# Table warm-up activations, chunk-interleaved Mamba front end on ScalarE, VectorE and TensorE, and a flattened expert GELU loop with a new TensorE order

A Trainium2 kernel in raw Bass, reviewed for correctness before it was run.

## The reference

~~~python
import numpy as np
import jax
import jax.numpy as jnp
def _softmax(x, axis=-1):
    return jax.nn.softmax(x, axis=axis)
def _gelu(x):
    return jax.nn.gelu(x, approximate=True)
def _silu(x):
    return jax.nn.silu(x)
def _sigmoid(x):
    return jax.nn.sigmoid(x)
def _layernorm(x, axis=-1, eps=1e-05):
    m = jnp.mean(x, axis=axis, keepdims=True)
    v = jnp.var(x, axis=axis, keepdims=True)
    return (x - m) / jnp.sqrt(v + eps)
def _scatter_add(tgt, idx, src, axis=0):
    return tgt.at[idx].add(src)
def _segment_sum(src, seg, n):
    return jax.ops.segment_sum(src, seg, n)
kernel_name = 'mk_sandwich_d1_jaxref_r8_37ff7d'
def setup_inputs(seed: int=0):
    np.random.seed(seed)
    _w = jnp.asarray
    def _L0_attn_setup():
        import jax, jax.numpy as jnp
        import numpy as np
        D_MODEL, D_INNER, D_STATE, D_CONV, DT_RANK = (128, 256, 16, 4, 64)
        B, T = (2, 256)
        def rmsnorm(x):
            eps = jnp.asarray(jnp.finfo(x.dtype).eps, x.dtype)
            return x * jax.lax.rsqrt(jnp.mean(jnp.square(x), axis=-1, keepdims=True) + eps)
        def silu(x):
            return x * jax.nn.sigmoid(x)
        def mamba(xn, in_proj_w, conv_w, conv_b, x_proj_w, dt_proj_w, dt_proj_b, A_log, D, out_proj_w):
            b, t, _ = xn.shape
            xz = jnp.einsum('btd,ed->bte', xn, in_proj_w)
            x_in, z = jnp.split(xz, 2, axis=-1)
            x_pad = jnp.pad(x_in, ((0, 0), (D_CONV - 1, 0), (0, 0)))
            x_conv = sum((conv_w[:, k] * x_pad[:, k:k + t, :] for k in range(D_CONV))) + conv_b
            x_conv = silu(x_conv)
            x_dbl = jnp.einsum('bte,fe->btf', x_conv, x_proj_w)
            dt_low = x_dbl[..., :DT_RANK]
            B_ssm = x_dbl[..., DT_RANK:DT_RANK + D_STATE]
            C_ssm = x_dbl[..., DT_RANK + D_STATE:]
            dt = jax.nn.softplus(jnp.einsum('btr,er->bte', dt_low, dt_proj_w) + dt_proj_b)
            A = -jnp.exp(A_log)
            def step(h, inp):
                dt_t, B_t, C_t, u_t = inp
                dA = jnp.exp(dt_t[..., None] * A)
                h = h * dA + (dt_t * u_t)[..., None] * B_t[:, None, :]
                y = jnp.einsum('bes,bs->be', h, C_t)
                return (h, y)
            tm = lambda a: jnp.swapaxes(a, 0, 1)
            h0 = jnp.zeros((b, D_INNER, D_STATE), xn.dtype)
            _, ys = jax.lax.scan(step, h0, (tm(dt), tm(B_ssm), tm(C_ssm), tm(x_conv)))
            y = tm(ys) + x_conv * D
            y = y * silu(z)
            return jnp.einsum('bte,de->btd', y, out_proj_w)
        key = jax.random.key(seed)
        ks = jax.random.split(key, 12)
        s = 0.02
        A_log = jnp.log(jnp.broadcast_to(jnp.arange(1, D_STATE + 1, dtype=jnp.float32), (D_INNER, D_STATE)))
        return {'x': jax.random.normal(ks[0], (B, T, D_MODEL), jnp.float32), 'in_proj_w': jax.random.normal(ks[1], (2 * D_INNER, D_MODEL), jnp.float32) * s, 'conv_w': jax.random.normal(ks[2], (D_INNER, D_CONV), jnp.float32) * 0.2, 'conv_b': jax.random.normal(ks[3], (D_INNER,), jnp.float32) * s, 'x_proj_w': jax.random.normal(ks[4], (DT_RANK + 2 * D_STATE, D_INNER), jnp.float32) * s, 'dt_proj_w': jax.random.normal(ks[5], (D_INNER, DT_RANK), jnp.float32) * 0.1, 'dt_proj_b': jax.random.normal(ks[6], (D_INNER,), jnp.float32) * 0.1 - 4.0, 'A_log': A_log, 'D': jax.random.normal(ks[7], (D_INNER,), jnp.float32) * s, 'out_proj_w': jax.random.normal(ks[8], (D_MODEL, D_INNER), jnp.float32) * s, 'c_fc_w': jax.random.normal(ks[9], (2 * D_MODEL, D_MODEL), jnp.float32) * s, 'c_proj_w': jax.random.normal(ks[10], (D_MODEL, 2 * D_MODEL), jnp.float32) * s}
    _L0_attn_in = _L0_attn_setup()
    def _L0_ffn_setup():
        import jax, jax.numpy as jnp
        import numpy as np
        CAPACITY_FACTOR = 1.0
        key = jax.random.key(seed)
        ks = jax.random.split(key, 5)
        B, S, D, E, F = (2, 256, 128, 8, 512)
        x = jax.random.normal(ks[0], (B, S, D), dtype=jnp.float32)
        Ws = jax.random.normal(ks[1], (D, E), dtype=jnp.float32) * (1.0 / np.sqrt(D))
        bs = jnp.zeros((E,), dtype=jnp.float32)
        W1 = jax.random.normal(ks[2], (E, D, F), dtype=jnp.float32) * (1.0 / np.sqrt(D))
        b1 = jnp.zeros((E, F), dtype=jnp.float32)
        W2 = jax.random.normal(ks[3], (E, F, D), dtype=jnp.float32) * (1.0 / np.sqrt(F))
        b2 = jnp.zeros((E, D), dtype=jnp.float32)
        return {'x': x, 'Ws': Ws, 'bs': bs, 'W1': W1, 'b1': b1, 'W2': W2, 'b2': b2}
    _L0_ffn_in = _L0_ffn_setup()
    _d = {'L0_attn_x': _L0_attn_in['x'], 'L0_attn_in_proj_w': _L0_attn_in['in_proj_w'], 'L0_attn_conv_w': _L0_attn_in['conv_w'], 'L0_attn_conv_b': _L0_attn_in['conv_b'], 'L0_attn_x_proj_w': _L0_attn_in['x_proj_w'], 'L0_attn_dt_proj_w': _L0_attn_in['dt_proj_w'], 'L0_attn_dt_proj_b': _L0_attn_in['dt_proj_b'], 'L0_attn_A_log': _L0_attn_in['A_log'], 'L0_attn_D': _L0_attn_in['D'], 'L0_attn_out_proj_w': _L0_attn_in['out_proj_w'], 'L0_attn_c_fc_w': _L0_attn_in['c_fc_w'], 'L0_attn_c_proj_w': _L0_attn_in['c_proj_w'], 'L0_ffn_Ws': _L0_ffn_in['Ws'], 'L0_ffn_bs': _L0_ffn_in['bs'], 'L0_ffn_W1': _L0_ffn_in['W1'], 'L0_ffn_b1': _L0_ffn_in['b1'], 'L0_ffn_W2': _L0_ffn_in['W2'], 'L0_ffn_b2': _L0_ffn_in['b2']}
    _x0 = _d['L0_attn_x']
    _d['L0_attn_x'] = jax.random.normal(jax.random.fold_in(jax.random.key(seed), 1), (2, 1024, 128), dtype=_x0.dtype)
    del _x0
    return _d
def reference(L0_attn_x, L0_attn_in_proj_w, L0_attn_conv_w, L0_attn_conv_b, L0_attn_x_proj_w, L0_attn_dt_proj_w, L0_attn_dt_proj_b, L0_attn_A_log, L0_attn_D, L0_attn_out_proj_w, L0_attn_c_fc_w, L0_attn_c_proj_w, L0_ffn_Ws, L0_ffn_bs, L0_ffn_W1, L0_ffn_b1, L0_ffn_W2, L0_ffn_b2):
    def _L0_attn_ref(x, in_proj_w, conv_w, conv_b, x_proj_w, dt_proj_w, dt_proj_b, A_log, D, out_proj_w, c_fc_w, c_proj_w):
        import jax, jax.numpy as jnp
        import numpy as np
        D_MODEL, D_INNER, D_STATE, D_CONV, DT_RANK = (128, 256, 16, 4, 64)
        B, T = (2, 256)
        def rmsnorm(x):
            eps = jnp.asarray(jnp.finfo(x.dtype).eps, x.dtype)
            return x * jax.lax.rsqrt(jnp.mean(jnp.square(x), axis=-1, keepdims=True) + eps)
        def silu(x):
            return x * jax.nn.sigmoid(x)
        def mamba(xn, in_proj_w, conv_w, conv_b, x_proj_w, dt_proj_w, dt_proj_b, A_log, D, out_proj_w):
            b, t, _ = xn.shape
            xz = jnp.einsum('btd,ed->bte', xn, in_proj_w)
            x_in, z = jnp.split(xz, 2, axis=-1)
            x_pad = jnp.pad(x_in, ((0, 0), (D_CONV - 1, 0), (0, 0)))
            x_conv = sum((conv_w[:, k] * x_pad[:, k:k + t, :] for k in range(D_CONV))) + conv_b
            x_conv = silu(x_conv)
            x_dbl = jnp.einsum('bte,fe->btf', x_conv, x_proj_w)
            dt_low = x_dbl[..., :DT_RANK]
            B_ssm = x_dbl[..., DT_RANK:DT_RANK + D_STATE]
            C_ssm = x_dbl[..., DT_RANK + D_STATE:]
            dt = jax.nn.softplus(jnp.einsum('btr,er->bte', dt_low, dt_proj_w) + dt_proj_b)
            A = -jnp.exp(A_log)
            def step(h, inp):
                dt_t, B_t, C_t, u_t = inp
                dA = jnp.exp(dt_t[..., None] * A)
                h = h * dA + (dt_t * u_t)[..., None] * B_t[:, None, :]
                y = jnp.einsum('bes,bs->be', h, C_t)
                return (h, y)
            tm = lambda a: jnp.swapaxes(a, 0, 1)
            h0 = jnp.zeros((b, D_INNER, D_STATE), xn.dtype)
            _, ys = jax.lax.scan(step, h0, (tm(dt), tm(B_ssm), tm(C_ssm), tm(x_conv)))
            y = tm(ys) + x_conv * D
            y = y * silu(z)
            return jnp.einsum('bte,de->btd', y, out_proj_w)
        x = x + mamba(rmsnorm(x), in_proj_w, conv_w, conv_b, x_proj_w, dt_proj_w, dt_proj_b, A_log, D, out_proj_w)
        h = rmsnorm(x)
        h = jnp.square(jax.nn.relu(jnp.einsum('btd,ed->bte', h, c_fc_w)))
        x = x + jnp.einsum('bte,de->btd', h, c_proj_w)
        return x
    def _L0_ffn_ref(x, Ws, bs, W1, b1, W2, b2):
        import jax, jax.numpy as jnp
        import numpy as np
        CAPACITY_FACTOR = 1.0
        B, S, D = x.shape
        E = Ws.shape[1]
        N = B * S
        k = int(CAPACITY_FACTOR * N / E)
        xf = x.reshape(N, D)
        route_prob = jax.nn.softmax(xf @ Ws + bs, axis=-1).T
        route_vals, routes = jax.lax.top_k(route_prob, k)
        xin = xf[routes]
        h = jax.nn.gelu(jnp.einsum('ekd,edf->ekf', xin, W1) + b1[:, None, :])
        out = jnp.einsum('ekf,efd->ekd', h, W2) + b2[:, None, :]
        out = out * route_vals[..., None]
        final = jnp.zeros((N, D), dtype=x.dtype).at[routes.reshape(-1)].add(out.reshape(-1, D))
        return final.reshape(B, S, D)
    x = L0_attn_x
    x = x + _layernorm(_L0_attn_ref(_layernorm(x, axis=-1), L0_attn_in_proj_w, L0_attn_conv_w, L0_attn_conv_b, L0_attn_x_proj_w, L0_attn_dt_proj_w, L0_attn_dt_proj_b, L0_attn_A_log, L0_attn_D, L0_attn_out_proj_w, L0_attn_c_fc_w, L0_attn_c_proj_w), axis=-1)
    x = x + _layernorm(_L0_ffn_ref(_layernorm(x, axis=-1), L0_ffn_Ws, L0_ffn_bs, L0_ffn_W1, L0_ffn_b1, L0_ffn_W2, L0_ffn_b2), axis=-1)
    return x
_drawn_inputs = setup_inputs
def setup_inputs(seed=0):
    import zlib
    import numpy as np
    out = dict(_drawn_inputs(seed))
    spreads = {'L0_ffn_bs': (0.0, 0.1), 'L0_ffn_b1': (0.0, 0.1), 'L0_ffn_b2': (0.0, 0.1)}
    factors = {'L0_attn_in_proj_w': 8.0,
     'L0_attn_conv_w': 6.706,
     'L0_attn_conv_b': 8.0,
     'L0_attn_x_proj_w': 8.0,
     'L0_attn_dt_proj_w': 8.0,
     'L0_attn_dt_proj_b': 8.0,
     'L0_attn_A_log': 8.0,
     'L0_attn_D': 200.0,
     'L0_attn_out_proj_w': 8.0,
     'L0_attn_c_fc_w': 64.0,
     'L0_attn_c_proj_w': 64.0}
    for name, (base, spread) in spreads.items():
        noise = np.random.default_rng([zlib.crc32(name.encode()), seed]).standard_normal(out[name].shape)
        drawn = base * np.exp(spread * noise) if base else spread * noise
        out[name] = jnp.asarray(drawn.astype(out[name].dtype))
    for name, factor in factors.items():
        out[name] = (out[name] * factor).astype(out[name].dtype)
    return out
~~~

## The kernel before

This version passed the check below.

Parts that the change does not touch are left out, as marked.

~~~python
from contextlib import ExitStack
import concourse.bass as bass
from concourse import mybir
ALU = mybir.AluOpType
ACT = mybir.ActivationFunctionType
F32 = mybir.dt.float32
BF16 = mybir.dt.bfloat16
I32 = mybir.dt.int32
AX_X = mybir.AxisListType.X
LN_EPS = 1e-05
RMS_EPS = 2.0 ** -23
ONE_BITS = 30
def sandwich_kernel(nc, x, in_w_t, conv_w, conv_b, xp_w_t, dt_w_t, dt_b, a_log, d_skip, out_w_t,
                    fc_w_t, pr_w_t, ws, bs, w1, b1, w2, b2, out):
    B, T, DM = x.shape
    DI = conv_w.shape[0]
    NS = a_log.shape[1]
    TAPS = conv_w.shape[1]
    R = dt_w_t.shape[0]
    E, _, F = w1.shape
    P = 128
    N = B * T
    NT = N // P
    TB = T // P
    CH = 512
    HC = T // CH
    CT = CH // P
    H = DI // P
    XR = R + 2 * NS
    LO = 16
    KSEL = N // E
    SH = KSEL // P
    HI = KSEL // LO
    LOW_HI = P // LO
    FK = F // P
    FH = fc_w_t.shape[1] // P
    RING = 4
    XP = 4
    STEP_BITS = 3
    NTHR = 2 ** STEP_BITS - 1
    ROUNDS = ONE_BITS // STEP_BITS
    CLEARED = 48
    NC = B * HC
    TAILS = 3
    NLOADS = 14
    assert E * HI == P and DM == P and H == 2 and HC == 2 and TB == 8 and E * NT == P and SH == 2 and FH == 2 and 2 * NC == 8
    assert NS % RING == 0 and ROUNDS * STEP_BITS == ONE_BITS
    bc_dram = nc.dram_tensor("bc_rows", (B, 2, NS, T), F32, kind="Internal").ap()
    ROW = DM + E
    xb_dram = nc.dram_tensor("ffn_in_rows", (N, ROW), F32, kind="Internal").ap()
    fin_dram = nc.dram_tensor("ffn_sum_rows", (N, DM), F32, kind="Internal").ap()
    with ExitStack() as ctx:
        def sb(name, shape, dt=F32):
            return ctx.enter_context(nc.sbuf_tensor(name, shape, dt))
        def sem(name):
            return ctx.enter_context(nc.semaphore(name))
# ... lines 57 to 65 left out
        b2r = sb("b2r", [P, E, DM])
        NB1 = E * FK
        vrows = sb("vrows", [NB1 + 6, P])
        vcol = sb("vcol", [P, NB1 + 6])
        alog = sb("alog", [P, H, NS])
        aexp = sb("aexp", [P, H, NS])
# ... lines 72 to 75 left out
        ones_b = sb("ones_b", [P, P], BF16)
        earlier = sb("earlier_token", [P, P], BF16)
        iota_p = sb("iota_p", [P, 1], I32)
        iota_pf = sb("iota_pf", [P, 1])
        iota_n = sb("iota_n", [P, 2 * LO], I32)
        iota_b = sb("iota_b", [P, 2 * LO], BF16)
        grp = sb("grp", [P, 3], I32)
        grpf = sb("grpf", [P, 3])
        of_expert = sb("of_expert", [P, E])
        of_slot8 = sb("of_slot8", [P, LOW_HI])
        of_half = sb("of_half", [P, E, SH])
        fresh = sb("fresh", [P, E, NT])
        jrow = sb("jrow", [P, NTHR + 1], I32)
        jbits = sb("jbits", [P, ROUNDS, NTHR + 1], I32)
        zero = sb("zero", [P, P])
        X = sb("X", [P, NT, DM])
        XA = sb("XA", [P, NT, DM])
        LG = sb("LG", [P, E, NT])
        XC = sb("XC", [P, B, H, T])
        SZ = sb("SZ", [P, B, H, T])
        DT = sb("DT", [P, B, H, T])
        DU = sb("DU", [P, B, H, T])
        DA = sb("DA", [P, 2, H, T])
        DB = sb("DB", [P, RING, H, T])
        BC = sb("BC", [P, RING, 2, T])
        bst = sb("bst", [P, NC, CT, 6])
        mv = sb("mv", [P, NC, CT, 2])
        vv = sb("vv", [P, NC, 2, CT])
        rs = sb("rs", [P, NC, 2, CT])
        DAf = DA[:, :, :, :].rearrange("p r h t -> p (r h t)")
        DBf = DB[:, :, :, :].rearrange("p r h t -> p (r h t)")
        BCf = BC[:, :, :, :].rearrange("p r w t -> p (r w t)")
        def lent(ring, at, *dims):
            n = 1
            for d in dims:
# ... lines 111 to 113 left out
            v = ring[:, at:at + n]
            return v.rearrange(f"p ({names}) -> p {names}", **kw) if len(dims) > 1 else v
        NX = H * (TAPS - 1 + T)
        xin = lent(BCf, 0, B, H, TAPS - 1 + T)
        xn = lent(BCf, B * NX, NC, CT, DM)
        xnT = lent(DAf, 0, NC, CH)
        dbl = lent(DAf, NC * CH, NC, CH)
        tmp1 = [lent(DBf, (2 * b) * H * T, HC, H, CH) for b in range(B)]
        tmp2 = [lent(DBf, (2 * b + 1) * H * T, HC, H, CH) for b in range(B)]
        x2 = lent(DBf, 0, NC, CT, DM)
        hn = lent(DBf, 2048, NC, CT, DM)
        hnT = lent(DBf, 4096, NC, CH)
        xbT = lent(DBf, 6144, NC, CH)
        rel = lent(BCf, 0, NC, FH, CH)
        xb = lent(BCf, 4096, NC, CT, DM)
        sq = lent(BCf, 6144, NC, CT, DM)
# ... lines 130 to 135 left out
        PT = sb("PT", [P, NT, E])
# ... lines 137 to 173 left out
        PS = ctx.enter_context(nc.psum_tensor("PS", [P, 8, CH], F32))
# ... lines 175 to 206 left out
        @block.sync
        def _(sp):
            for c in range(NC):
                ts = slice(c * CT, (c + 1) * CT)
# ... lines 211 to 244 left out
            for c in range(NC):
                sp.wait_ge(s_xb, c + 1)
                sp.dma_start(xb_dram.rearrange("(t p) d -> p t d", p=P)[:, c * CT:(c + 1) * CT, 0:DM],
                             xb[:, c, :, :]).then_inc(s_xw, 16)
            def load_expert(e):
                sp.dma_start(w1s[:, e % XP, :], w1[e, :, :]).then_inc(s_wl[e % XP], 16)
                sp.dma_start(w2s[:, e % XP, :, :], w2[e, :, :].rearrange("(k p) d -> p k d", p=P)
                             ).then_inc(s_wl[e % XP], 16)
            for e in range(XP):
                load_expert(e)
            sp.wait_ge(s_pt, 1)
            sp.dma_start(xb_dram.rearrange("(t p) d -> p t d", p=P)[:, :, DM:ROW], PT[:, :, :]).then_inc(s_pw, 16)
            for e in range(XP, E):
                sp.wait_ge(s_o2, 2 + e - XP + 1)
                load_expert(e)
            sp.wait_ge(s_sc, CLEARED + 32 * E)
# ... lines 261 to 267 left out
        @block.gpsimd
        def _(pool):
            pool.sem_inc(s_dB, RING)
            pool.memset(zero[:, :], 0.0)
# ... lines 272 to 276 left out
            pool.memset(fresh[:, :, :], 1.0)
            pool.drain().then_inc(s_const, 1)
            pool.affine_select(out=ident[:, :], in_=ident[:, :], compare_op=ALU.not_equal, fill=1.0, base=0,
                               pattern=[[-1, P]], channel_multiplier=1).then_inc(s_id, 1)
# ... lines 281 to 285 left out
            pool.iota(jrow[:, :], pattern=[[1, NTHR + 1]], base=0, channel_multiplier=0)
            pool.drain().then_inc(s_const, 1)
            for c in range(NC):
                pool.wait_ge(s_mv, c + 1)
# ... lines 290 to 295 left out
            for t in range(0, NT, 6):
                n = min(6, NT - t)
                pool.dma_start(fin_dram.rearrange("(t p) d -> p t d", p=P)[:, t:t + n, :],
                               zero[:, :].unsqueeze(1).broadcast_to([P, n, DM])).then_inc(s_sc, 16)
            for c in range(TAILS):
                b, hc = divmod(c, HC)
# ... lines 302 to 304 left out
                pool.drain()
                pool.wait_ge(s_ex, c + 1)
                pool.tensor_tensor(tmp1[b][:, hc, :, :], tmp1[b][:, hc, :, :], tmp2[b][:, hc, :, :], ALU.add).then_inc(s_sp, 1)
            pool.wait_ge(s_du, HC)
            for b in range(B):
                with pool.Fori(0, NS // RING) as it:
                    s = it * RING
                    for i in range(RING):
                        if i == 2:
                            pool.wait_ge(s_du, NC)
                        pool.wait_ge(s_bc[i], s * (16 // RING) + (b * (NS // RING) * 16 + 16))
                        pool.wait_ge(s_y, s + (b * NS + i + 1))
# ... lines 317 to 331 left out
            pool.tensor_copy(PT[:, :, :], LG[:, :, :].rearrange("p e t -> p t e")).then_inc(s_pt, 1)
            def gather(e):
                for j in range(SH):
                    pool.indirect_dma_start(
                        out=xi[e % XP][:, j, :], out_offset=None, in_=xb_dram[:, :],
                        in_offset=bass.IndirectOffsetOnAxis(ap=idx[:, e, j:j + 1], axis=0)).then_inc(s_gt[e % XP], 16)
            def scatter(e):
                pool.wait_ge(s_os, 2 + e + 1)
                pool.wait_ge(s_sc, CLEARED + e * 32)
                for j in range(SH):
                    pool.indirect_dma_start(
                        out=fin_dram[:, :], out_offset=bass.IndirectOffsetOnAxis(ap=idx[:, e, j:j + 1], axis=0),
                        in_=ost[e % 2][:, j, :], in_offset=None, compute_op=ALU.add).then_inc(s_sc, 16)
            pool.wait_ge(s_xw, 16 * NC)
            pool.wait_ge(s_sc, CLEARED)
            pool.wait_ge(s_pw, 16)
            pool.wait_ge(s_idx, 1)
            for e in range(XP):
                gather(e)
            for e in range(E):
                scatter(e)
                if e + XP < E:
                    pool.wait_ge(s_gt[e % XP], 32)
                    gather(e + XP)
            for c in range(NT // CT):
                pool.wait_ge(s_st5, c + 1)
                pool.tensor_scalar(vv5[:, c, :], mv5[:, c, :, 1], LN_EPS, None, ALU.add).then_inc(s_v5, 1)
                pool.wait_ge(s_v5, c + 1)
                pool.tensor_tensor(rs5[:, c, :], vv5[:, c, :], expn[:, 0:CT], ALU.pow).then_inc(s_r5, 1)
        @block.scalar
        def _(act):
            act.sem_inc(s_xit, 2)
            act.sem_inc(s_ge, 2)
            for c in range(NC):
                act.wait_ge(s_xtp, c + 1)
                act.copy(xnT[:, c, :], PS[:, 2 * c, :]).then_inc(s_xt, 1)
            for c in range(NC):
                b, hc = divmod(c, HC)
                act.wait_ge(s_xip, c + 1)
                act.copy(xin[:, b, :, TAPS - 1 + hc * CH:TAPS - 1 + (hc + 1) * CH],
                         PS[:, 2 * c:2 * c + 2, :]).then_inc(s_xi, 1)
            act.wait_ge(s_vc, 1)
            for c in range(NC):
                b, hc = divmod(c, HC)
                n = slice(hc * CH, (hc + 1) * CH)
                act.wait_ge(s_zp, c + 1)
                act.activation(SZ[:, b, :, n], PS[:, 2 * c:2 * c + 2, :], ACT.Silu).then_inc(s_z, 1)
            for c in range(NC):
                b, hc = divmod(c, HC)
                n = slice(hc * CH, (hc + 1) * CH)
                act.wait_ge(s_cv, c + 1)
                for h in range(H):
                    last = act.activation(XC[:, b, h, n], tmp2[b][:, hc, h, :], ACT.Silu, bias=convb[:, h:h + 1])
                last.then_inc(s_xc, 1)
            for c in range(NC):
                act.wait_ge(s_dbp, c + 1)
                act.copy(dbl[0:XR, c, :], PS[0:XR, 2 * c, :]).then_inc(s_db, 1)
            act.activation(aexp[:, :, :], alog[:, :, :], ACT.Exp).then_inc(s_ae, 1)
            for b in range(B):
                for hc in range(HC):
                    act.wait_ge(s_dtp, b * HC + hc + 1)
                    for h in range(H):
                        last = act.activation(tmp2[b][:, hc, h, :], PS[:, 2 * (b * HC + hc) + h, :], ACT.Abs,
                                              bias=dtb[:, h:h + 1])
                    last.then_inc(s_ab, 1)
                for hc in range(HC):
                    n = slice(hc * CH, (hc + 1) * CH)
                    act.wait_ge(s_ab, b * HC + hc + 1)
                    act.activation(DU[:, b, :, n], tmp2[b][:, hc, :, :], ACT.Exp, scale=-1.0).then_inc(s_eu, 1)
                for hc in range(HC):
                    n = slice(hc * CH, (hc + 1) * CH)
                    act.wait_ge(s_eu, b * HC + hc + 1)
                    act.activation(tmp2[b][:, hc, :, :], DU[:, b, :, n], ACT.Ln, bias=1.0).then_inc(s_ex, 1)
            act.wait_ge(s_an, 1)
            act.wait_ge(s_bw, 16 * NC)
            act.wait_ge(s_du, HC)
            for b in range(B):
                with act.Fori(0, NS // RING) as it:
                    s = it * RING
                    for i in range(RING):
                        act.wait_ge(s_h, s + (b * NS + i + 1))
                        for h in range(H):
                            last = act.activation(DA[:, i % 2, h, :], DT[:, b, h, :], ACT.Exp,
                                                  scale=aneg[:, h, bass.ds(s + i, 1)])
                        last.then_inc(s_dA, 1)
            for c in range(NC):
                act.wait_ge(s_x2, c + 1)
                for j in range(CT):
                    last = act.activation(sq[:, c, j, :], x2[:, c, j, :], ACT.Square, scale=float(DM) ** -0.5,
                                          accum_out=ssq[:, c, j:j + 1])
                last.then_inc(s_sq, 1)
            for c in range(NC):
                act.wait_ge(s_htp, c + 1)
                act.copy(hnT[:, c, :], PS[:, 2 * c + 1, :]).then_inc(s_ht, 1)
            for c in range(NC):
                act.wait_ge(s_fp, c + 1)
                act.activation(rel[:, c, :, :], PS[:, 2 * c:2 * c + 2, :], ACT.Relu).then_inc(s_re, 1)
            for c in range(NC):
                act.wait_ge(s_xbp, c + 1)
                act.copy(xbT[:, c, :], PS[:, 2 * c + 1, :]).then_inc(s_xbt, 1)
            act.wait_ge(s_sub, 1)
            act.activation(LG[:, :, :], LG[:, :, :], ACT.Exp).then_inc(s_pe, 1)
            with act.Fori(0, E // XP) as it:
                e = it * XP
                def take_turned(u):
                    act.wait_ge(s_xtu, e + (u + 1))
                    act.copy(xiT[u % 2][:, :], PS[:, 2 + u % 2, 0:KSEL]).then_inc(s_xit, 1)
                def gelu(u):
                    act.wait_ge(s_hp, e + (u + 1))
                    act.wait_ge(s_o2, e + (u + 1))
                    for k in range(FK):
                        last = act.activation(hT[u % 2][:, k, :],
                                              PS[:, 4 + 2 * (u % 2) + k // 2, (k % 2) * KSEL:(k % 2 + 1) * KSEL],
                                              ACT.Gelu_apprx_tanh, bias=vcol[:, bass.ds(e * FK + (u * FK + k), 1)])
                    last.then_inc(s_ge, 1)
                take_turned(0)
                take_turned(1)
                gelu(0)
                take_turned(2)
                gelu(1)
                take_turned(3)
                gelu(2)
                gelu(3)
            for c in range(NC5):
                act.wait_ge(s_nb, c + 1)
                act.wait_ge(s_r5, c + 1)
                for j in range(CT):
                    last = act.activation(fin[:, c, j, :], fin[:, c, j, :], ACT.Identity, scale=rs5[:, c, j:j + 1],
                                          bias=nb5[:, c, j:j + 1])
                last.then_inc(s_nm, 1)
        @block.vector
        def _(dve):
            dve.sem_inc(s_g, RING)
            dve.sem_inc(s_h, 2)
            dve.sem_inc(s_os, 2)
            dve.wait_ge(s_const, 2)
            dve.tensor_copy(iota_b[:, :], iota_n[:, :])
            dve.tensor_copy(iota_pf[:, :], iota_p[:, :])
# ... lines 470 to 476 left out
            for dst, n, col in ((of_expert[:, :], E, 0), (of_slot8[:, :], LOW_HI, 1),
                                (of_half[:, :, :].rearrange("p e j -> p (e j)"), E * SH, 2)):
                dve.tensor_scalar(dst, iota_n[:, 0:n], grpf[:, col:col + 1], None, ALU.is_equal)
            def layer_stats(rows, c, done):
                for j in range(CT):
                    dve.bn_stats(bst[:, c, j, :], rows(j))
# ... lines 483 to 495 left out
            dve.wait_ge(s_vt, 1)
            dve.tensor_copy(vcol[:, :], PS[:, 7, 0:NB1 + 6]).then_inc(s_vc, 1)
            dve.wait_ge(s_vc, 1)
            for h in range(H):
                last = dve.tensor_scalar(diagd[:, h, :], ident[:, :], dcol[:, h:h + 1], None, ALU.mult)
            last.then_inc(s_dd, 1)
            dve.wait_ge(s_w, 16 * NLOADS)
            for c in range(NC):
                b, hc = divmod(c, HC)
                dve.wait_ge(s_xi, c + 1)
                for k in range(TAPS):
                    for h in range(H):
                        shifted = xin[:, b, h, hc * CH + k:hc * CH + k + CH]
                        if k == 0:
                            last = dve.tensor_scalar(tmp2[b][:, hc, h, :], shifted, convw[:, h, 0:1], None, ALU.mult)
                        else:
                            last = dve.scalar_tensor_tensor(tmp2[b][:, hc, h, :], shifted, convw[:, h, k:k + 1],
                                                            tmp2[b][:, hc, h, :], ALU.mult, ALU.add)
                    if k < TAPS - 1:
                        dve.drain()
                last.then_inc(s_cv, 1)
            for t in range(NT):
                c, j = divmod(t, CT)
                dve.tensor_scalar(XA[:, t, :], X[:, t, :], mv[:, c, j, 0:1], rs[:, c, 0, j:j + 1], ALU.subtract, ALU.mult)
            def parts(c):
                b, hc = divmod(c, HC)
                n = slice(hc * CH, (hc + 1) * CH)
                dve.wait_ge(s_ab, c + 1)
                for h in range(H):
                    last = dve.tensor_scalar(DT[:, b, h, n], PS[:, 2 * c + h, :], dtb[:, h:h + 1], 0.0, ALU.add, ALU.max)
                last.then_inc(s_vm, 1)
            def log_argument(c):
                b, hc = divmod(c, HC)
                dve.wait_ge(s_eu, c + 1)
                dve.tensor_scalar(tmp1[b][:, hc, :, :], DU[:, b, :, hc * CH:(hc + 1) * CH], 1.0, -1.0,
                                  ALU.add, ALU.add).then_inc(s_e1, 1)
            parts(0)
            parts(1)
            log_argument(0)
            parts(2)
            log_argument(1)
            parts(3)
            dve.wait_ge(s_ae, 1)
            dve.tensor_scalar(aneg[:, :, :], aexp[:, :, :], -1.0, None, ALU.mult).then_inc(s_an, 1)
            log_argument(2)
            log_argument(3)
            for c in range(NC):
                b, hc = divmod(c, HC)
                n = slice(hc * CH, (hc + 1) * CH)
                tail = tmp1[b][:, hc, :, :]
                if c < TAILS:
                    dve.wait_ge(s_sp, c + 1)
                else:
                    dve.tensor_tensor(tail, DU[:, b, :, n], tail, ALU.subtract)
                    dve.wait_ge(s_ex, c + 1)
                    dve.drain()
                    dve.tensor_tensor(tail, tail, tmp2[b][:, hc, :, :], ALU.add)
                    dve.drain()
                dve.tensor_tensor(tail, tail, DU[:, b, :, n], ALU.min)
                dve.drain()
                dve.tensor_tensor(DT[:, b, :, n], DT[:, b, :, n], tail, ALU.add)
                dve.drain()
                dve.tensor_tensor(DU[:, b, :, n], DT[:, b, :, n], XC[:, b, :, n], ALU.mult).then_inc(s_du, 1)
            for b in range(B):
                with dve.Fori(0, NS // RING) as it:
                    s = it * RING
                    for i in range(RING):
                        dve.wait_ge(s_dA, s + (b * NS + i + 1))
                        dve.wait_ge(s_dB, s + (b * NS + i + 1 + RING))
                        for h in range(H):
                            last = dve.tensor_tensor_scan(DB[:, i, h, :], DA[:, i % 2, h, :], DB[:, i, h, :], 0.0,
                                                          ALU.mult, ALU.add)
                        last.then_inc(s_h, 1)
                        dve.wait_ge(s_h, s + (b * NS + i + 3))
                        dve.tensor_tensor(DB[:, i, :, :], DB[:, i, :, :],
                                          BC[:, i, 1, :].unsqueeze(1).broadcast_to([P, H, T]), ALU.mult
                                          ).then_inc(s_g, 1)
            for c in range(NC):
                b, hc = divmod(c, HC)
                n = slice(hc * CH, (hc + 1) * CH)
                dve.wait_ge(s_y, (b + 1) * NS + RING)
                dve.tensor_tensor(SZ[:, b, :, n], PS[:, 2 * c:2 * c + 2, :], SZ[:, b, :, n], ALU.mult).then_inc(s_yg, 1)
            for c in range(NC):
                ts = slice(c * CT, (c + 1) * CT)
                dve.wait_ge(s_op, c + 1)
                dve.tensor_tensor(x2[:, c, :, :], XA[:, ts, :],
                                  PS[:, 2 * c, :].rearrange("p (t d) -> p t d", t=CT), ALU.add).then_inc(s_x2, 1)
            for c in range(NC):
                dve.wait_ge(s_r2, c + 1)
                for j in range(CT):
                    last = dve.tensor_scalar(hn[:, c, j, :], x2[:, c, j, :], rs2[:, c, j:j + 1], None, ALU.mult)
                last.then_inc(s_hn, 1)
            for c in range(NC):
                dve.wait_ge(s_re, c + 1)
                dve.tensor_tensor(rel[:, c, :, :], PS[:, 2 * c:2 * c + 2, :], rel[:, c, :, :], ALU.mult).then_inc(s_hd, 1)
            for c in range(NC):
                dve.wait_ge(s_pp, c + 1)
                dve.tensor_tensor(x2[:, c, :, :], x2[:, c, :, :],
                                  PS[:, 2 * c, :].rearrange("p (t d) -> p t d", t=CT), ALU.add)
                dve.drain()
                layer_stats(lambda j: x2[:, c, j, :], c, s_st3)
# ... lines 597 to 621 left out
            dve.tensor_tensor(LG[:, :, :], LG[:, :, :], mx[:, :].unsqueeze(1).broadcast_to([P, E, NT]),
                              ALU.subtract).then_inc(s_sub, 1)
            dve.memset(base[:, :], 0)
            dve.wait_ge(s_pe, 1)
# ... lines 626 to 629 left out
            dve.tensor_tensor(LG[:, :, :], LG[:, :, :], rsm[:, :].unsqueeze(1).broadcast_to([P, E, NT]),
                              ALU.mult).then_inc(s_pr, 1)
            with dve.Fori(0, ROUNDS // 2) as it:
                for i in range(2):
                    r = it * 2 + i
                    dve.tensor_tensor(thr[:, :, :], jbits[:, r, :].unsqueeze(2).broadcast_to([P, NTHR + 1, E]),
                                      base[:, :].unsqueeze(1).broadcast_to([P, NTHR + 1, E]),
                                      ALU.bitwise_or).then_inc(s_th, 1)
                    dve.wait_ge(s_th, it * 6 + (3 * i + 1))
                    dve.tensor_tensor(reach[:, :, :, :],
                                      LG[:, :, :].rearrange("p e t -> p t e").unsqueeze(2).broadcast_to([P, NT, NTHR, E]),
# ... lines 641 to 643 left out
                    dve.scalar_tensor_tensor(thr[:, 1:, :].bitcast(F32),
                                             PS[:, 7, 0:NTHR * E].rearrange("p (j e) -> p j e", e=E), KSEL - 0.5,
                                             thr[:, 1:, :].bitcast(F32), ALU.is_ge, ALU.mult).then_inc(s_th, 1)
                    dve.wait_ge(s_th, it * 6 + (3 * i + 2))
                    dve.tensor_reduce(base[:, :].bitcast(F32), thr[:, :, :].bitcast(F32).rearrange("p j e -> p e j"), AX_X,
                                      ALU.max).then_inc(s_th, 1)
                    dve.wait_ge(s_th, it * 6 + (3 * i + 3))
            kth = base[:, :].bitcast(F32).unsqueeze(2).broadcast_to([P, E, NT])
            dve.tensor_tensor(ge[:, 0, :, :], LG[:, :, :], kth, ALU.is_gt)
            dve.tensor_tensor(ge[:, 1, :, :], LG[:, :, :], kth, ALU.is_equal).then_inc(s_rw, 1)
            flat = lambda a: a.rearrange("p e t -> p (e t)")
            def ranks(tile_totals, among_tile):
                dve.tensor_copy(tot[:, :, :], tile_totals)
                dve.drain()
# ... lines 658 to 673 left out
            dve.drain()
            dve.tensor_tensor(sel[:, :, :], rank[:, :, :], ge[:, 0, :, :], ALU.add).then_inc(s_rw, 1)
            dve.wait_ge(s_rt, 2)
            ranks(et(PS[:, 5, 0:P]), et(PS[:, 5, P:2 * P]))
# ... lines 678 to 694 left out
            dve.tensor_tensor(ohv[:, :, 1, :, :].rearrange("p t e l -> p t (e l)"),
                              ohl[:, :, :, :].rearrange("p t e l -> p t (e l)"),
                              iota_b[:, 0:NT].unsqueeze(2).broadcast_to([P, NT, E * LO]), ALU.mult).then_inc(s_oh, 1)
            dve.wait_ge(s_dp, 1)
            dve.tensor_tensor(dm[:, :, :, :].rearrange("p v e l -> p v e l"),
# ... lines 700 to 706 left out
            dve.tensor_tensor(spread[:, :, :], tok[:, :].unsqueeze(1).broadcast_to([P, LOW_HI, LO]),
                              of_slot8[:, :].unsqueeze(2).broadcast_to([P, LOW_HI, LO]), ALU.mult).then_inc(s_spd, 1)
            dve.wait_ge(s_ixp, 1)
            dve.tensor_copy(idx[:, :, :].rearrange("p e j -> p (e j)"), PS[:, 3, 0:E * SH]).then_inc(s_idx, 1)
            with dve.Fori(0, E // XP) as it:
                e = it * XP
                for u in range(XP):
                    dve.wait_ge(s_o2, e + (u + 3))
                    dve.wait_ge(s_sc, e * 32 + (u * 32 + CLEARED - 32))
                    dve.tensor_tensor(ost[u % 2][:, :, :], PS[:, u % 2, 0:SH * DM].rearrange("p (j d) -> p j d", j=SH),
# ... lines 717 to 730 left out
            for c in range(NC5):
                dve.wait_ge(s_r5, c + 1)
                dve.scalar_tensor_tensor(nb5[:, c, :], mv5[:, c, :, 0], -1.0, rs5[:, c, :], ALU.mult, ALU.mult).then_inc(s_nb, 1)
            for c in range(NC5):
                dve.wait_ge(s_nm, c + 1)
                dve.tensor_tensor(res[:, c, :, :], fin[:, c, :, :], XA[:, c * CT:(c + 1) * CT, :], ALU.add).then_inc(s_res, 1)
        @block.tensor
        def _(pe):
            pe.sem_inc(s_y, RING)
            pe.sem_inc(s_o2, 2)
            pe.wait_ge(s_id, 1)
            for c in range(NC):
                pe.wait_ge(s_xn, c + 1)
                for j in range(CT):
                    last = pe.transpose(PS[:, 2 * c, j * P:(j + 1) * P], xn[:, c, j, :], ident[:, :])
                last.then_inc(s_xtp, 1)
            pe.wait_ge(s_w, 16 * NLOADS)
            pe.transpose(PS[:, 7, 0:NB1 + 6], vrows[:, :], ident[0:NB1 + 6, 0:NB1 + 6]).then_inc(s_vt, 1)
            pe.wait_ge(s_wi, 16)
            for c in range(NC):
                pe.wait_ge(s_xt, c + 1)
                if c == NC - 1:
                    pe.wait_ge(s_vc, 1)
                for h in range(H):
                    last = pe.matmul(PS[:, 2 * c + h, :], win[:, h * P:(h + 1) * P], xnT[:, c, :],
                                     start=True, stop=True)
                last.then_inc(s_xip, 1)
            for c in range(NC):
                pe.wait_ge(s_xi, c + 1)
                for h in range(H):
                    last = pe.matmul(PS[:, 2 * c + h, :], win[:, DI + h * P:DI + (h + 1) * P], xnT[:, c, :],
                                     start=True, stop=True)
                last.then_inc(s_zp, 1)
            def x_dbl(c):
                b, hc = divmod(c, HC)
                pe.wait_ge(s_xc, c + 1)
                pe.wait_ge(s_z, c + 1)
                for h in range(H):
                    last = pe.matmul(PS[0:XR, 2 * c, :], xpw[:, h, :], XC[:, b, h, hc * CH:(hc + 1) * CH],
                                     start=(h == 0), stop=(h == H - 1))
                last.then_inc(s_dbp, 1)
            def dt(c):
                pe.wait_ge(s_db, c + 1)
                for h in range(H):
                    last = pe.matmul(PS[:, 2 * c + h, :], dtw[:, h * P:(h + 1) * P], dbl[0:R, c, :],
                                     start=True, stop=True)
                last.then_inc(s_dtp, 1)
            x_dbl(0)
            x_dbl(1)
            dt(0)
            x_dbl(2)
            dt(1)
            x_dbl(3)
            dt(2)
            dt(3)
            pe.wait_ge(s_dd, 1)
            for c in range(NC):
                b, hc = divmod(c, HC)
                pe.wait_ge(s_vm, c + 1)
                for h in range(H):
                    pe.matmul(PS[:, 2 * c + h, :], diagd[:, h, :], XC[:, b, h, hc * CH:(hc + 1) * CH],
                              start=True, stop=False, skip_group_check=True)
            for b in range(B):
                with pe.Fori(0, NS // RING) as it:
                    s = it * RING
                    for i in range(RING):
                        pe.wait_ge(s_g, s + (b * NS + i + 1 + RING))
                        for h in range(H):
                            for hc in range(HC):
                                last = pe.matmul(PS[:, 2 * (b * HC + hc) + h, :], ident[:, :],
                                                 DB[:, i, h, hc * CH:(hc + 1) * CH], start=False, stop=False,
                                                 skip_group_check=True)
                        last.then_inc(s_y, 1)
            for c in range(NC):
                b, hc = divmod(c, HC)
                pe.wait_ge(s_yg, c + 1)
                for j in range(CT):
                    t = slice((hc * CT + j) * P, (hc * CT + j + 1) * P)
                    for h in range(H):
                        last = pe.matmul(PS[:, 2 * c, j * DM:(j + 1) * DM], SZ[:, b, h, t], outw[:, h, :],
                                         start=(h == 0), stop=(h == H - 1))
                last.then_inc(s_op, 1)
# ... lines 813 to 835 left out
            for c in range(NC):
# ... lines 837 to 840 left out
                last.then_inc(s_lp, 1)
            pe.wait_ge(s_const, 2)
            with pe.Fori(0, ROUNDS) as r:
                pe.wait_ge(s_cn, r + 1)
# ... lines 845 to 864 left out
            with pe.Fori(0, E // XP) as it:
                e = it * XP
                def turn(u):
                    pe.wait_ge(s_gt[u], e * (32 // XP) + 32)
                    pe.wait_ge(s_xit, e + (u + 1))
                    for j in range(SH):
                        last = pe.transpose(PS[:, 2 + u % 2, j * P:(j + 1) * P], xi[u][:, j, 0:DM], ident[:, :])
                    last.then_inc(s_xtu, 1)
                def first_product(u):
                    pe.wait_ge(s_xit, e + (u + 3))
                    pe.wait_ge(s_wl[u], e * (32 // XP) + 32)
                    pe.wait_ge(s_ge, e + (u + 1))
                    for k in range(FK):
                        last = pe.matmul(PS[:, 4 + 2 * (u % 2) + k // 2, (k % 2) * KSEL:(k % 2 + 1) * KSEL],
                                         w1s[:, u, k * P:(k + 1) * P], xiT[u % 2][:, :], start=True, stop=True)
                    last.then_inc(s_hp, 1)
                def second_product(u):
                    pe.wait_ge(s_ge, e + (u + 3))
                    pe.wait_ge(s_os, e + (u + 1))
                    for j in range(SH):
                        for k in range(FK):
                            last = pe.matmul(PS[:, u % 2, j * DM:(j + 1) * DM], hT[u % 2][:, k, j * P:(j + 1) * P],
                                             w2s[:, u, k, :], start=(k == 0), stop=(k == FK - 1))
                    last.then_inc(s_o2, 1)
                turn(0)
                turn(1)
                first_product(0)
                first_product(1)
                turn(2)
                second_product(0)
                turn(3)
                second_product(1)
                first_product(2)
                first_product(3)
                second_product(2)
                second_product(3)
_INS = ["x", "in_proj_w", "conv_w", "conv_b", "x_proj_w", "dt_proj_w", "dt_proj_b", "A_log", "D", "out_proj_w",
        "c_fc_w", "c_proj_w"]
_TURNED = {"in_proj_w", "x_proj_w", "dt_proj_w", "out_proj_w", "c_fc_w", "c_proj_w"}
_FFN = ["Ws", "bs", "W1", "b1", "W2", "b2"]
def kernel(**inputs):
    import numpy as _np
    import concourse.bacc as _bacc
    from concourse import mybir as _mybir
    from concourse.bass_utils import run_bass_kernel_spmd as _run
    nc = _bacc.Bacc("TRN2", target_bir_lowering=False, num_devices=1)
    arrays, args = {}, []
    for name in ["L0_attn_" + n for n in _INS] + ["L0_ffn_" + n for n in _FFN]:
# ... lines 913 to 917 left out
        args.append(nc.dram_tensor(f"in_{name}_dram", a.shape, _mybir.dt.from_np(a.dtype), kind="ExternalInput").ap())
    out = nc.dram_tensor("out_0_dram", inputs["L0_attn_x"].shape, _mybir.dt.float32, kind="ExternalOutput").ap()
# ... lines 920 to 923 left out
~~~

## The change

The change overlaps work that used to run as full passes over the four 512-token chunks. The z product, SiLU, x_proj, dt and softplus steps of one chunk now run among those of the next chunk, and on VectorE the first two softplus tails come before `log_argument(2)` and `log_argument(3)`. Two one-column activations on `zero` bring in the Silu and Gelu tables before the data arrives. In the expert phase the ScalarE loop is written out flat, and TensorE starts `first_product(0)` and `first_product(2)` earlier, to shorten the wait between turning tokens and applying GELU.

~~~diff
--- before.py
+++ after.py
@@ -87,8 +87,9 @@
         fresh = sb("fresh", [P, E, NT])
         jrow = sb("jrow", [P, NTHR + 1], I32)
         jbits = sb("jbits", [P, ROUNDS, NTHR + 1], I32)
         zero = sb("zero", [P, P])
+        warm = sb("table_warmer", [P, 2])
         X = sb("X", [P, NT, DM])
         XA = sb("XA", [P, NT, DM])
         LG = sb("LG", [P, E, NT])
         XC = sb("XC", [P, B, H, T])
@@ -361,8 +362,10 @@
         @block.scalar
         def _(act):
             act.sem_inc(s_xit, 2)
             act.sem_inc(s_ge, 2)
+            act.wait_ge(s_const, 1)
+            act.activation(warm[:, 0:1], zero[:, 0:1], ACT.Silu)
             for c in range(NC):
                 act.wait_ge(s_xtp, c + 1)
                 act.copy(xnT[:, c, :], PS[:, 2 * c, :]).then_inc(s_xt, 1)
             for c in range(NC):
@@ -370,39 +373,63 @@
                 act.wait_ge(s_xip, c + 1)
                 act.copy(xin[:, b, :, TAPS - 1 + hc * CH:TAPS - 1 + (hc + 1) * CH],
                          PS[:, 2 * c:2 * c + 2, :]).then_inc(s_xi, 1)
             act.wait_ge(s_vc, 1)
-            for c in range(NC):
-                b, hc = divmod(c, HC)
-                n = slice(hc * CH, (hc + 1) * CH)
+            def silu_z(c):
+                b, hc = divmod(c, HC)
                 act.wait_ge(s_zp, c + 1)
-                act.activation(SZ[:, b, :, n], PS[:, 2 * c:2 * c + 2, :], ACT.Silu).then_inc(s_z, 1)
-            for c in range(NC):
-                b, hc = divmod(c, HC)
-                n = slice(hc * CH, (hc + 1) * CH)
+                act.activation(SZ[:, b, :, hc * CH:(hc + 1) * CH], PS[:, 2 * c:2 * c + 2, :], ACT.Silu).then_inc(s_z, 1)
+            def silu_conv(c):
+                b, hc = divmod(c, HC)
                 act.wait_ge(s_cv, c + 1)
                 for h in range(H):
-                    last = act.activation(XC[:, b, h, n], tmp2[b][:, hc, h, :], ACT.Silu, bias=convb[:, h:h + 1])
+                    last = act.activation(XC[:, b, h, hc * CH:(hc + 1) * CH], tmp2[b][:, hc, h, :], ACT.Silu,
+                                          bias=convb[:, h:h + 1])
                 last.then_inc(s_xc, 1)
-            for c in range(NC):
+            def take_x_dbl(c):
                 act.wait_ge(s_dbp, c + 1)
                 act.copy(dbl[0:XR, c, :], PS[0:XR, 2 * c, :]).then_inc(s_db, 1)
+            def absolute(c):
+                b, hc = divmod(c, HC)
+                act.wait_ge(s_dtp, c + 1)
+                for h in range(H):
+                    last = act.activation(tmp2[b][:, hc, h, :], PS[:, 2 * c + h, :], ACT.Abs, bias=dtb[:, h:h + 1])
+                last.then_inc(s_ab, 1)
+            def exponential(c):
+                b, hc = divmod(c, HC)
+                act.wait_ge(s_ab, c + 1)
+                act.activation(DU[:, b, :, hc * CH:(hc + 1) * CH], tmp2[b][:, hc, :, :], ACT.Exp, scale=-1.0
+                               ).then_inc(s_eu, 1)
+            def logarithm(c):
+                b, hc = divmod(c, HC)
+                act.wait_ge(s_eu, c + 1)
+                act.activation(tmp2[b][:, hc, :, :], DU[:, b, :, hc * CH:(hc + 1) * CH], ACT.Ln, bias=1.0
+                               ).then_inc(s_ex, 1)
+            silu_z(0)
+            silu_conv(0)
+            silu_z(1)
+            take_x_dbl(0)
+            silu_conv(1)
+            silu_z(2)
+            absolute(0)
+            take_x_dbl(1)
+            silu_z(3)
+            silu_conv(2)
+            absolute(1)
+            take_x_dbl(2)
+            silu_conv(3)
+            exponential(0)
+            exponential(1)
+            absolute(2)
+            take_x_dbl(3)
             act.activation(aexp[:, :, :], alog[:, :, :], ACT.Exp).then_inc(s_ae, 1)
-            for b in range(B):
-                for hc in range(HC):
-                    act.wait_ge(s_dtp, b * HC + hc + 1)
-                    for h in range(H):
-                        last = act.activation(tmp2[b][:, hc, h, :], PS[:, 2 * (b * HC + hc) + h, :], ACT.Abs,
-                                              bias=dtb[:, h:h + 1])
-                    last.then_inc(s_ab, 1)
-                for hc in range(HC):
-                    n = slice(hc * CH, (hc + 1) * CH)
-                    act.wait_ge(s_ab, b * HC + hc + 1)
-                    act.activation(DU[:, b, :, n], tmp2[b][:, hc, :, :], ACT.Exp, scale=-1.0).then_inc(s_eu, 1)
-                for hc in range(HC):
-                    n = slice(hc * CH, (hc + 1) * CH)
-                    act.wait_ge(s_eu, b * HC + hc + 1)
-                    act.activation(tmp2[b][:, hc, :, :], DU[:, b, :, n], ACT.Ln, bias=1.0).then_inc(s_ex, 1)
+            logarithm(0)
+            logarithm(1)
+            absolute(3)
+            exponential(2)
+            exponential(3)
+            logarithm(2)
+            logarithm(3)
             act.wait_ge(s_an, 1)
             act.wait_ge(s_bw, 16 * NC)
             act.wait_ge(s_du, HC)
             for b in range(B):
@@ -430,29 +457,27 @@
                 act.wait_ge(s_xbp, c + 1)
                 act.copy(xbT[:, c, :], PS[:, 2 * c + 1, :]).then_inc(s_xbt, 1)
             act.wait_ge(s_sub, 1)
             act.activation(LG[:, :, :], LG[:, :, :], ACT.Exp).then_inc(s_pe, 1)
-            with act.Fori(0, E // XP) as it:
-                e = it * XP
-                def take_turned(u):
-                    act.wait_ge(s_xtu, e + (u + 1))
-                    act.copy(xiT[u % 2][:, :], PS[:, 2 + u % 2, 0:KSEL]).then_inc(s_xit, 1)
-                def gelu(u):
-                    act.wait_ge(s_hp, e + (u + 1))
-                    act.wait_ge(s_o2, e + (u + 1))
-                    for k in range(FK):
-                        last = act.activation(hT[u % 2][:, k, :],
-                                              PS[:, 4 + 2 * (u % 2) + k // 2, (k % 2) * KSEL:(k % 2 + 1) * KSEL],
-                                              ACT.Gelu_apprx_tanh, bias=vcol[:, bass.ds(e * FK + (u * FK + k), 1)])
-                    last.then_inc(s_ge, 1)
-                take_turned(0)
-                take_turned(1)
-                gelu(0)
-                take_turned(2)
-                gelu(1)
-                take_turned(3)
-                gelu(2)
-                gelu(3)
+            def take_turned(e):
+                act.wait_ge(s_xtu, e + 1)
+                act.copy(xiT[e % 2][:, :], PS[:, 2 + e % 2, 0:KSEL]).then_inc(s_xit, 1)
+            def gelu(e):
+                act.wait_ge(s_hp, e + 1)
+                act.wait_ge(s_o2, e + 1)
+                for k in range(FK):
+                    last = act.activation(hT[e % 2][:, k, :],
+                                          PS[:, 4 + 2 * (e % 2) + k // 2, (k % 2) * KSEL:(k % 2 + 1) * KSEL],
+                                          ACT.Gelu_apprx_tanh, bias=vcol[:, e * FK + k:e * FK + k + 1])
+                last.then_inc(s_ge, 1)
+            act.activation(warm[:, 1:2], zero[:, 0:1], ACT.Gelu_apprx_tanh)
+            take_turned(0)
+            for e in range(E):
+                if (e + 1) % XP:
+                    take_turned(e + 1)
+                gelu(e)
+                if (e + 1) % XP == 0 and e + 1 < E:
+                    take_turned(e + 1)
             for c in range(NC5):
                 act.wait_ge(s_nb, c + 1)
                 act.wait_ge(s_r5, c + 1)
                 for j in range(CT):
@@ -528,35 +553,39 @@
                 b, hc = divmod(c, HC)
                 dve.wait_ge(s_eu, c + 1)
                 dve.tensor_scalar(tmp1[b][:, hc, :, :], DU[:, b, :, hc * CH:(hc + 1) * CH], 1.0, -1.0,
                                   ALU.add, ALU.add).then_inc(s_e1, 1)
+            def tail(c):
+                b, hc = divmod(c, HC)
+                n = slice(hc * CH, (hc + 1) * CH)
+                rest = tmp1[b][:, hc, :, :]
+                if c < TAILS:
+                    dve.wait_ge(s_sp, c + 1)
+                else:
+                    dve.tensor_tensor(rest, DU[:, b, :, n], rest, ALU.subtract)
+                    dve.wait_ge(s_ex, c + 1)
+                    dve.drain()
+                    dve.tensor_tensor(rest, rest, tmp2[b][:, hc, :, :], ALU.add)
+                    dve.drain()
+                dve.tensor_tensor(rest, rest, DU[:, b, :, n], ALU.min)
+                dve.drain()
+                dve.tensor_tensor(DT[:, b, :, n], DT[:, b, :, n], rest, ALU.add)
+                dve.drain()
+                dve.tensor_tensor(DU[:, b, :, n], DT[:, b, :, n], XC[:, b, :, n], ALU.mult).then_inc(s_du, 1)
             parts(0)
             parts(1)
             log_argument(0)
-            parts(2)
             log_argument(1)
-            parts(3)
             dve.wait_ge(s_ae, 1)
             dve.tensor_scalar(aneg[:, :, :], aexp[:, :, :], -1.0, None, ALU.mult).then_inc(s_an, 1)
+            parts(2)
+            tail(0)
+            parts(3)
+            tail(1)
             log_argument(2)
             log_argument(3)
-            for c in range(NC):
-                b, hc = divmod(c, HC)
-                n = slice(hc * CH, (hc + 1) * CH)
-                tail = tmp1[b][:, hc, :, :]
-                if c < TAILS:
-                    dve.wait_ge(s_sp, c + 1)
-                else:
-                    dve.tensor_tensor(tail, DU[:, b, :, n], tail, ALU.subtract)
-                    dve.wait_ge(s_ex, c + 1)
-                    dve.drain()
-                    dve.tensor_tensor(tail, tail, tmp2[b][:, hc, :, :], ALU.add)
-                    dve.drain()
-                dve.tensor_tensor(tail, tail, DU[:, b, :, n], ALU.min)
-                dve.drain()
-                dve.tensor_tensor(DT[:, b, :, n], DT[:, b, :, n], tail, ALU.add)
-                dve.drain()
-                dve.tensor_tensor(DU[:, b, :, n], DT[:, b, :, n], XC[:, b, :, n], ALU.mult).then_inc(s_du, 1)
+            tail(2)
+            tail(3)
             for b in range(B):
                 with dve.Fori(0, NS // RING) as it:
                     s = it * RING
                     for i in range(RING):
@@ -754,9 +783,9 @@
                 for h in range(H):
                     last = pe.matmul(PS[:, 2 * c + h, :], win[:, h * P:(h + 1) * P], xnT[:, c, :],
                                      start=True, stop=True)
                 last.then_inc(s_xip, 1)
-            for c in range(NC):
+            def z_product(c):
                 pe.wait_ge(s_xi, c + 1)
                 for h in range(H):
                     last = pe.matmul(PS[:, 2 * c + h, :], win[:, DI + h * P:DI + (h + 1) * P], xnT[:, c, :],
                                      start=True, stop=True)
@@ -774,15 +803,19 @@
                 for h in range(H):
                     last = pe.matmul(PS[:, 2 * c + h, :], dtw[:, h * P:(h + 1) * P], dbl[0:R, c, :],
                                      start=True, stop=True)
                 last.then_inc(s_dtp, 1)
+            z_product(0)
+            z_product(1)
             x_dbl(0)
+            z_product(2)
+            dt(0)
+            z_product(3)
             x_dbl(1)
-            dt(0)
+            dt(1)
             x_dbl(2)
-            dt(1)
+            dt(2)
             x_dbl(3)
-            dt(2)
             dt(3)
             pe.wait_ge(s_dd, 1)
             for c in range(NC):
                 b, hc = divmod(c, HC)
@@ -886,16 +919,16 @@
                             last = pe.matmul(PS[:, u % 2, j * DM:(j + 1) * DM], hT[u % 2][:, k, j * P:(j + 1) * P],
                                              w2s[:, u, k, :], start=(k == 0), stop=(k == FK - 1))
                     last.then_inc(s_o2, 1)
                 turn(0)
+                first_product(0)
                 turn(1)
-                first_product(0)
                 first_product(1)
                 turn(2)
                 second_product(0)
+                first_product(2)
                 turn(3)
                 second_product(1)
-                first_product(2)
                 first_product(3)
                 second_product(2)
                 second_product(3)
 _INS = ["x", "in_proj_w", "conv_w", "conv_b", "x_proj_w", "dt_proj_w", "dt_proj_b", "A_log", "D", "out_proj_w",
~~~

## The check

The check is the build for the chip, then a run in the instruction-level simulator with its race detector on. The run must end, and the outputs must be finite and agree with the reference within bounds. The ways it can end:

A. it passes
B. a data race: two accesses to the same memory (SBUF, PSUM or DRAM) that nothing orders, a PSUM bank conflict among them
C. a semaphore race: a wait that different increments can meet, or an increment or clear that is not ordered with a wait and can change what the wait sees
D. deadlock or hang: instructions wait on each other for ever, whether the build finds the cycle, the simulator stops, or the run times out
E. NaN or inf turns up in an output or on the way
F. wrong values: finite, but they differ from the reference by more than the check allows
G. a read of memory that was never written or still holds another tile's data, or an access out of bounds
H. the build refuses the kernel: no space, an operand or instruction that the hardware rules do not allow, or a check of the builder such as low-precision accumulation
I. the chip stops the program with an error

## The review, before the run

**Order of events, front end.** This is the main deadlock risk, so ScalarE's list is walked against TensorE's.
- `silu_z(0)`, `silu_conv(0)` and `silu_z(1)` need z products 0 and 1 and `s_cv` 1. All of these precede `x_dbl(0)` on TensorE.
- `take_x_dbl(0)` needs `x_dbl(0)`, which needs `s_xc` 1 and `s_z` 1. Both are met.
- `silu_z(2)` and `absolute(0)` need `z_product(2)` and `dt(0)`. `dt(0)` needs `s_db` 1, which is met.
- `take_x_dbl(1)` needs `x_dbl(1)`, so `s_xc` 2 and `s_z` 2. Both were issued earlier.
- `absolute(1)` needs `s_db` 2. `take_x_dbl(2)` needs `s_xc` 3, and `silu_conv(2)` comes before it.
- `absolute(2)`, `take_x_dbl(3)` and `absolute(3)` follow the same pattern.

VectorE's `tail(0)` and `tail(1)` wait for `s_sp` 1 and 2. These need `s_e1` and `s_ex` 1 and 2, and those are reached without help from `parts(2)` or `parts(3)`. Pool's third tail waits for `log_argument(2)`, which nothing before it blocks. No cycle exists. Every semaphore is still raised in chunk order by one engine.

**PSUM banks.** Chunk c keeps banks 2c and 2c+1. Each hand-over has a wait: `s_xi`, `s_zp`, `s_z` (in `x_dbl`), `s_dbp`, `s_db`, `s_dtp`, `s_ab`, `s_vm`. The Trainium skill's "PSUM — Partial Sum Buffer" asks for ordering by bank and quadrant. Interleaving only puts different chunks, hence different banks, in flight.

**Lent rings.** This deserves the least trust, because program order used to give more than the waits said.
- `s_db >= 1` once implied that all four convolutions were done; now only `s_db >= 4` does. `BC` overlays `xin`, so the BC loads depend on this, and the SP lines are not shown. ScalarE waits for `s_bw` 64 before its first `DA` write. SP must therefore issue all four row writes before its ring loop, or the old version would have hung. The last write needs `s_db` 4, hence `x_dbl(3)`, `s_xc` 4 and `s_cv` 4.
- `s_du >= 2` no longer implies `log_argument(2)` and `log_argument(3)`. Pool then writes only `DB` slots 0 and 1, which are `tmp1[0]` and `tmp2[0]`. Slots 2 and 3 wait at `if i == 2: pool.wait_ge(s_du, NC)`.
- `DA` overlays `xnT` and `dbl`. ScalarE has already seen `s_zp` 4, `s_dtp` 4 and `s_bw` 64.

**Same-engine hazards on VectorE.** `tail(3)` reads the `tmp1` chunk that `log_argument(3)` wrote. The drains inside `tail(2)` lie between them. `DT` from `parts(c)` is likewise separated by a drain in `tail(c)`. `tail(c)` overwrites `DU` only after `s_sp` or `s_ex` shows that the logarithm has read it, and Pool's subtraction is behind `s_sp`.

**Expert phase.** The flat ScalarE order is t0 t1 g0 t2 g1 t3 g2 g3 t4 t5 g4 t6 g5 t7 g6 g7, exactly the old loop's order. `take_turned(4)` comes after `gelu(3)`, as it must, because `turn(4)` follows `second_product(3)`. Bias columns and bank parities are unchanged, as XP is even.

TensorE is walked with the initial 2s:
- `first_product(0)` needs `s_xit` 3, after t0.
- `first_product(2)` needs `s_xit` 5 (t2) and `s_ge` 3 (g0).
- `turn(3)` needs `s_xit` 4.
- `second_product(1)` needs `s_ge` 4 (g1), which needs only `s_hp` 2 and `s_o2` 2.
- `first_product(3)` needs t3, and the second trip adds 4 throughout.

Nothing waits on a later step. `xiT` is overwritten by t(e) only after g(e-2) saw `s_hp`. `hT` is protected by `s_o2`. `first_product(0)` writes banks 4 and 5 after `turn(0)` saw `s_gt`, which follows `s_idx` and thus every VectorE read of the ranking banks.

**Warm-up.** `zero` is set before the drain that raises `s_const` to 1, and ScalarE waits for 1. The two writes go to separate columns of `warm`, and nothing reads them. The tile costs 8 bytes per partition.

**Numerics.** Operations, operands and association are unchanged.

Chances: A 92%, B 3%, C 1%, D 2%, E 0.3%, F 0.7%, G 0.3%, H 0.6%, I 0.1%.

Forecast: A

## The result

The version passed the check.

## An earlier try

An earlier version of this change deadlocked:

~~~text
DeadlockException: Deadlock detected!
simulate(): machine quiescent with 6 timeline(s) still parked — deadlock:
  core 0 I-1611: parked on SemWait { wait: SyncWait { sync_type: semaphore, id: 183, ant_name: Some("w2_product"), wait_mode: sem_ge_reg, wait_value: None, wait_reg: Some("DVE_tmp_1607") }, receive_overhead_ns: 11 }
  core 0 I-212: parked on SemWait { wait: SyncWait { sync_type: semaphore, id: 183, ant_name: Some("w2_product"), wait_mode: sem_ge_imm, wait_value: Some(6), wait_reg: None }, receive_overhead_ns: 0 }
  core 0 I-2156: parked on SemWait { wait: SyncWait { sync_type: semaphore, id: 182, ant_name: Some("gelu"), wait_mode: sem_ge_reg, wait_value: None, wait_reg: Some("PE_tmp_2136") }, receive_overhead_ns: 12 }
  core 0 I-479: parked on SemWait { wait: SyncWait { sync_type: semaphore, id: 184, ant_name: Some("expert_out"), wait_mode: sem_ge_imm, wait_value: Some(6), wait_reg: None }, receive_overhead_ns: 8 }
  core 0 I-836: parked on SemWait { wait: SyncWait { sync_type: semaphore, id: 179, ant_name: Some("gathered_turned"), wait_mode: sem_ge_imm, wait_value: Some(5), wait_reg: None }, receive_overhead_ns: 8 }
[cut]
~~~

From that version to this one:

~~~diff
--- before.py
+++ after.py
@@ -466,21 +466,23 @@
                 act.wait_ge(s_o2, e + 1)
                 for k in range(FK):
                     last = act.activation(hT[e % 2][:, k, :],
                                           PS[:, 4 + 2 * (e % 2) + k // 2, (k % 2) * KSEL:(k % 2 + 1) * KSEL],
                                           ACT.Gelu_apprx_tanh, bias=vcol[:, e * FK + k:e * FK + k + 1])
                 last.then_inc(s_ge, 1)
             act.activation(warm[:, 1:2], zero[:, 0:1], ACT.Gelu_apprx_tanh)
             take_turned(0)
             for e in range(E):
-                if e + 1 < E:
+                if (e + 1) % XP:
                     take_turned(e + 1)
                 gelu(e)
+                if (e + 1) % XP == 0 and e + 1 < E:
+                    take_turned(e + 1)
             for c in range(NC5):
                 act.wait_ge(s_nb, c + 1)
                 act.wait_ge(s_r5, c + 1)
                 for j in range(CT):
                     last = act.activation(fin[:, c, j, :], fin[:, c, j, :], ACT.Identity, scale=rs5[:, c, j:j + 1],
                                           bias=nb5[:, c, j:j + 1])
                 last.then_inc(s_nm, 1)
         @block.vector
         def _(dve):
~~~

## Which parts matter

Each of these was run through the same check:

- the change without its part at lines 365 to 404 (from `for c in range(NC):`) of the kernel before: deadlocked ("DeadlockException: Deadlock detected! / simulate(): machine quiescent with 28 timeline(s) still parked — deadlock: /   core 0 I-1053: parked on SemWait { wait: SyncWait { sync_type: semaphore, id: 205, ant_name: Some("softplus_abs"), wait_mode: sem_ge_imm, wait_value: Some(1), wait_reg: None }, receive_overhead_ns: 7 }")
- the change without its part at lines 535 to 558 (from `parts(2)`) of the kernel before: passed the check

## Why

**Expert loop: an earlier try decides.** TensorE, in one trip, ends with `second_product(2)` and `second_product(3)`. The next trip starts with `turn(0)`, which serves expert 4. `second_product(3)` waits at `pe.wait_ge(s_ge, e + (u + 3))`, that is 6. Two of those come from `act.sem_inc(s_ge, 2)`, so it needs four GELUs.

In the earlier try ScalarE ran `take_turned(e + 1)` before `gelu(e)` for every e below 7, so `take_turned(4)` came before `gelu(3)`. It waited for the fifth turn, which TensorE reaches only after `second_product(3)`. That in turn waited for `gelu(3)`, which ScalarE had not reached. The tool text fits:
- A wait on "gathered_turned" for 5 and a register wait on "gelu" are parked.
- "w2_product" is waited for at 6. `sp.wait_ge(s_o2, 2 + e - XP + 1)` gives 6 at e = 7, so only three second products had finished.
- "expert_out" at 6 is `scatter(3)`, since `pool.wait_ge(s_os, 2 + e + 1)` gives 6 there.

Matching these names to `s_xtu`, `s_ge`, `s_o2` and `s_os` is an inference from the values, as the declarations are left out.

This version skips the early take when `(e + 1) % XP` is 0 and takes after `gelu(e)` instead. The order becomes t0 t1 g0 t2 g1 t3 g2 g3 t4 t5 g4 t6 g5 t7 g6 g7. The only code difference between the deadlock and the pass is this condition with its late take.

Within a trip, `first_product(2)` now precedes `turn(3)`. It needs `s_xit` 5 (t2) and `s_ge` 3 (g0), both earlier than t3 on ScalarE. Banks 4 and 5 are therefore free of g0's reads when it writes them.

**Front end: a run with a part left out decides.** The new TensorE order puts `x_dbl(0)` before `z_product(2)`. With ScalarE's old order kept, all four z SiLUs come before the first convolution SiLU. ScalarE then stops at the third, on `act.wait_ge(s_zp, c + 1)` with c = 2. TensorE stops earlier in its own list, at `pe.wait_ge(s_xc, c + 1)` with c = 0. Each holds what the other wants, and that run deadlocked. The one wait printed, "softplus_abs" for 1, fits VectorE's `parts(0)`, stranded behind the cycle. The cycle itself is read from the code.

With ScalarE's new order, `silu_conv(0)` precedes `silu_z(2)`, and `take_x_dbl(0)` precedes `absolute(0)`. So `x_dbl(0)` and `dt(0)` find their inputs. TensorE's new order therefore needs ScalarE's new order; the opposite pairing, ScalarE new with TensorE old, was not run.

**VectorE order.** Leaving out the part from `parts(2)` on passed, so the new placement of the tails is not needed for correctness. In the new order `s_du` reaches 2 before `log_argument(2)`. `DB` slots 0 and 1 lie over `tmp1[0]` and `tmp2[0]`, whose users are done by then. Slots 2 and 3 lie over `tmp1[1]` and `tmp2[1]` and are held by `pool.wait_ge(s_du, NC)` at `i == 2`. Without that wait Pool could overwrite chunks 2 and 3 still in use (not run).

**PSUM.** Chunk c stays in banks 2c and 2c+1. `x_dbl(c)` waits for `s_z`, `dt(c)` for `s_db`, the skip product for `s_vm`. Interleaving puts other banks in flight, never the same one.

**Not settled.** The warm-up activations and the new expert order on TensorE were not run apart. The SP lines that load `BC` over `xin` are left out, so what orders them cannot be read here; the clean run under the race detector is the evidence that they are ordered.

## On a chip

Cross-engine order here rests on semaphore waits in the code, so different engine timing alone should not break it. VectorE's dependent steps in `tail` rest on explicit drains: the Trainium skill's "VectorE: DVE Perf Modes" measures stale same-engine reads on trn2 when nothing stands between writer and reader. Nothing shown ran this kernel on a chip.

## The review in hindsight

The forecast was right. The deciding step was writing out ScalarE's expert order in full and stating that `take_turned(4)` "comes after `gelu(3)`, as it must, because `turn(4)` follows `second_product(3)`". That is the edge on which the earlier try deadlocked. The front-end walk was also sound: it walked ScalarE's calls against TensorE's new list, taking the last ones as the same pattern, and the run that kept the old ScalarE order confirms that this pairing matters.

One argument was weaker than it was put. From the `s_bw` wait the review concluded that SP "must therefore issue all four row writes before its ring loop, or the old version would have hung". The printed code does not force that. `dve.sem_inc(s_g, RING)` suggests the first four ring loads need not wait for the scan loop. They need only batch 0's rows, so, written out ahead of the loop, they could come before the last two row writes without a hang. The conclusion that `BC` cannot overwrite a live `xin` was therefore not closed by that inference; the race-free run closed it.

## What to carry to other kernels

When a loop on one engine is flattened or software-pipelined while its partner engine keeps a loop, write both orders out across the trip boundary. A prefetch moved ahead by one step can wait for work that the partner does only after the step just postponed. When chunks are interleaved on one engine, walk the partners' lists too: a new order on one side with the old order on the other can deadlock although each is sound in its own set.
